# A change to a kernel

A Trainium2 kernel in raw Bass. Each change is traced through the code before it is run; then its result is given, and at the end why.

## The inputs

From the reference program:

~~~python
kernel_name = 'mk_adaln_d1_jaxref_r8_2b9be3'
~~~

The reference program's inputs, by name, type and shape:

~~~text
L0_attn_x: float32 [8, 512, 128]
L0_attn_Wq: float32 [128, 128]
L0_attn_bq: float32 [128]
L0_attn_Wk: float32 [128, 128]
L0_attn_bk: float32 [128]
L0_attn_Wv: float32 [128, 128]
L0_attn_bv: float32 [128]
L0_attn_Wp: float32 [128, 128]
L0_attn_bp: float32 [128]
L0_ffn_shared_gate: float32 [256, 128]
L0_ffn_shared_up: float32 [256, 128]
L0_ffn_shared_down: float32 [128, 256]
L0_ffn_gate_w: float32 [8, 128, 256]
L0_ffn_up_w: float32 [8, 128, 256]
L0_ffn_down_w: float32 [8, 256, 128]
L0_ffn_router_w: float32 [8, 128]
L0_ffn_routing_bias: float32 [8]
L0_c: float32 [8, 128]
L0_wmod: float32 [128, 768]
~~~

## The kernel

This version passes the check below. Parts that the changes do not touch are left out, as marked.

~~~python
from contextlib import ExitStack
import concourse.bass as bass
from concourse import mybir
ALU = mybir.AluOpType
ACT = mybir.ActivationFunctionType
AX_X = mybir.AxisListType.X
F32 = mybir.dt.float32
BF16 = mybir.dt.bfloat16
P = 128
B, T, C = 8, 512, 128
H = 16
DH = C // H
TT = T // P
HG = 4
G = H // HG
SLOTS = G * TT
E, I = 8, 256
# ... lines 18 to 24 stand in the diff
I32 = mybir.dt.int32
TOKENS = B * T
K_TOP = 2
REC = C + 2
# ... lines 29 to 32 left out
def adaln_block(nc: bass.Bass, x, Wq, bq, Wk, bk, Wv, bv, Wp, bp, sh_gate, sh_up, sh_down,
                gate_w, up_w, down_w, router_w, routing_bias, c, wmod, out):
    ctx = ExitStack()
    with ctx:
# ... lines 37 to 40 left out
        def sem(name):
            return ctx.enter_context(nc.semaphore(name))
        st_bank = [psum(f"st{i}", [P, T]) for i in range(2)]
        mx_bank = [psum(f"mx{i}", [P, 2, T]) for i in range(2)]
        pv_bank = psum("pv", [P, T])
        misc = psum("misc", [P, T])
        misc_bf = misc[:, :].bitcast(BF16)
        qs = [sb(f"qs{i}", [P, H, T], BF16) for i in range(2)]
        ks = [sb(f"ks{i}", [P, H, T], BF16) for i in range(2)]
        vs = [sb(f"vs{i}", [P, TT, H, 32]) for i in range(2)]
        pt = [sb(f"pt{i}", [P, HG, T]) for i in range(2)]
        gate_up = qs[0][:].rearrange("p h t -> p (h t)").bitcast(F32).rearrange("p (e i) -> p e i", e=E)
        down = ks[0][:].rearrange("p h t -> p (h t)").bitcast(F32)[:, 0:E * I].rearrange("p (e j c) -> p e j c", e=E, j=IC)
        scratch = [b[:].rearrange("p h t -> p (h t)") for b in pt]
        w_sgn = scratch[0][:, 0:4 * C].rearrange("p (i c) -> p i c", c=C)
# ... lines 56 to 62 stand in the diff
        alpha = sb("alpha", [P, 4])
        wT = sb("wT", [P, 4, C])
        bias_qkv = sb("bias_qkv", [P, 3])
        silu_T = sb("silu_T", [P, B])
# ... lines 67 to 69 left out
        ga_bc = sb("ga_bc", [P, B, C])
        gb_bc = sb("gb_bc", [P, B, C])
# ... lines 72 to 76 left out
        hT = sb("hT", [P, T])
        qk_f = [sb(f"qk_f{i}", [P, T]) for i in range(2)]
        qk_r = sb("qk_r", [P, T])
        qk_parts = [sb(f"qk_parts{i}", [P, PARTS, T], BF16) for i in range(2)]
        neg_max = [sb(f"neg_max{i}", [P, HG, TT]) for i in range(2)]
        m_rest = sb("m_rest", [P, HG * TT])
        m_parts = sb("m_parts", [P, PARTS, HG * TT], BF16)
        m_rows = [sb(f"m_rows{i}", [PARTS * HG * TT, P], BF16) for i in range(2)]
        y_strips = sb("y_strips", [P, T])
        y_rden = sb("y_rden", [P, TT, HG])
        y_tok = sb("y_tok", [P, TT, C])
        yT = sb("yT", [P, T])
        wp_ga = sb("wp_ga", [P, C])
# ... lines 90 to 95 stand in the diff
        router_bias = sb("router_bias", [P, E])
        shared_w = sb("shared_w", [P, 4, P])
        shared_down = sb("shared_down", [P, IC, C])
        expert_no = sb("expert_no", [P, E])
# ... lines 100 to 131 left out
        earlier = sb("earlier", [P, E, E])
# ... lines 133 to 148 left out
        odd_q, odd_k = (b[1][:].rearrange("p h t -> p (h t)").bitcast(F32) for b in (qs, ks))
# ... lines 150 to 153 left out
        unit_a = vs[0][:].rearrange("p t h d -> p (t h d)")
        unit_b = vs[1][:].rearrange("p t h d -> p (t h d)")
        xuT = [unit_a[:, i * P:(i + 1) * P] for i in range(2)]
        silu_u = [unit_a[:, 2 * P + i * I:2 * P + (i + 1) * I] for i in range(2)]
        act_u = [unit_b[:, i * I:(i + 1) * I] for i in range(2)]
# ... lines 159 to 165 stand in the diff
        w_loaded = sem("w_loaded")
        small_loaded = sem("small_loaded")
        c_loaded = sem("c_loaded")
        consts_ready = sem("consts_ready")
        setup_dve = sem("setup_dve")
        setup_pool = sem("setup_pool")
# ... lines 172 to 174 left out
        rstd1_ready = sem("rstd1_ready")
        ln1_ready = sem("ln1_ready")
        first_ready = sem("first_ready")
        rest_ready = sem("rest_ready")
# ... lines 179 to 185 stand in the diff
        h2_chain = sem("h2_chain")
        home_ready = sem("home_ready")
        sig_exp = sem("sig_exp")
        route_chain = sem("route_chain")
# ... lines 190 to 198 left out
        stack_loaded = [sem(f"stack_loaded{i}") for i in range(2)]
# ... lines 200 to 238 left out
        results_loaded = [sem(f"results_loaded{i}") for i in range(B)]
        results_added = sem("results_added")
        out_ready = sem("out_ready")
        out_chain = sem("out_chain")
# ... lines 243 to 253 stand in the diff
        silu_spread = sem("silu_spread")
        held = {e: sem(f"held_{n}") for n, e in (("sp", nc.sync.engine), ("pool", nc.gpsimd.engine), ("dve", nc.vector.engine),
                                                 ("pe", nc.tensor.engine))}
        BEFORE = ["wT", "c", "mod", "ln1_0", "q_0", "k_0", "v_0", "ln1_1", "q_1", "k_1", "shared1", "shared2", "m0"]
        AT_SLOT = [["v"], ["m1"], ["y3"], ["yT"], ["out"], ["m2"], ["y0"], ["ln1"], ["q"], ["m3"], ["h2T"], ["y1"],
                   ["lg", "m0"], ["y2"], ["k"], ["rank"]]
        STEADY = [u for slot in AT_SLOT for u in slot]
        OF_BEFORE = ("y3", "yT", "out", "h2T", "lg", "rank")
# ... lines 262 to 265 left out
        class Batch:
            def __init__(self, const, it=0):
                self.const, self.it = const, it
                self.n = 2 * it + const
                self.par = const % 2
                self.half = it + const // 2
            def plus(self, k):
                return Batch(self.const + k, self.it)
        def use(b, what):
            if b.const == -1:
                return BEFORE.index(what)
            if b.const == 0:
# ... lines 278 to 284 stand in the diff
        def batches(eng, body):
            body(B0, True, False)
            with eng.Fori(0, (B - 2) // 2) as it:
                for k in (1, 2):
                    body(Batch(k, it), False, False)
            body(B_LAST, False, True)
        def wide(b, n):
            return b.const == B - 1 and n >= SLOTS // 2
        def score_bank(b, n, hh):
            if wide(b, n) and hh >= 2:
                return mx_bank[1][:, hh % 2, :]
            return st_bank[hh % 2][:]
        def group_ahead(b, g):
            return (b, g + 2) if g + 2 < G else (b.plus(1), g + 2 - G)
        def first_part(dve, b, i, done):
            if b.const > 0:
                dve.wait_ge((q_stored, k_stored)[i], 48 * b.n)
            dve.wait_ge(misc_free, done + 1)
            dve.tensor_copy(qk_parts[i][:, 0, :], qk_f[i][:]).then_inc(first_ready, 1)
        def split_qk(eng, b, i):
            parts, f = qk_parts[i], qk_f[i]
            eng.wait_ge(first_ready, 2 * b.n + i + 1)
            if b.const > 0 or i > 0:
                eng.wait_ge(parts_ready, 2 * b.n + i)
            eng.tensor_tensor(qk_r[:], f[:], parts[:, 0, :], ALU.subtract).then_inc(rest_ready, 1)
            hold(eng, rest_ready, 4 * b.n + 2 * i + 1)
            eng.tensor_copy(parts[:, 1, :], qk_r[:]).then_inc(rest_ready, 1)
            eng.wait_ge(rest_ready, 4 * b.n + 2 * i + 2)
# ... lines 313 to 324 stand in the diff
        block = ctx.enter_context(nc.Block())
        @block.sync
        def _(sp):
            for i, w in enumerate((Wq, Wk, Wv, Wp)):
# ... lines 329 to 331 left out
            for i, v in enumerate((bq, bk, bv)):
# ... lines 333 to 336 left out
            sp.dma_start(nat[:, 0:2, :], sh_gate.rearrange("(j p) c -> p j c", p=P)).then_inc(shared_loaded, 16)
            sp.dma_start(nat[:, 2:4, :], sh_up.rearrange("(j p) c -> p j c", p=P)).then_inc(shared_loaded, 16)
            sp.dma_start(nat[:, 4:6, :], sh_down.rearrange("c (j i) -> c j i", j=IC)).then_inc(shared_loaded, 16)
            def load_x(b):
# ... lines 341 to 368 stand in the diff
                sp.dma_start(x_ep[:], x[bass.ds(b.n, 1)].rearrange("o (t p) c -> p (o t) c", p=P)).then_inc(x_ep_loaded, 16)
            load_x(B1)
            store_parts(B0)
            load_stacks(B0)
            load_x(B1.plus(1))
            store_parts(B1)
# ... lines 375 to 418 left out
            sp.wait_ge(q_stored, 48 * (B + 1))
            sp.wait_ge(k_stored, 48 * (B + 1))
        @block.gpsimd
        def _(pool):
            pool.memset(ident[:], 0.0).then_inc(setup_pool, 1)
            pool.wait_ge(setup_pool, 1)
            pool.affine_select(out=ident[:], in_=ident[:], compare_op=ALU.not_equal, fill=1.0, base=0,
                               pattern=[[-1, P]], channel_multiplier=1).then_inc(consts_ready, 1)
            pool.wait_ge(consts_ready, 1)
            pool.tensor_copy(ident_bf[:], ident[:]).then_inc(consts_ready, 1)
            pool.memset(minus_half[:], -0.5).then_inc(setup_pool, 1)
            pool.memset(ones_bf[:], 1.0).then_inc(setup_pool, 1)
            pool.wait_ge(setup_pool, 3)
            pool.affine_select(out=earlier_token[:], in_=ones_bf[:], compare_op=ALU.is_gt, fill=0.0, base=0,
                               pattern=[[1, P]], channel_multiplier=-1).then_inc(consts_ready, 1)
            pool.memset(marks[:], 0.0).then_inc(consts_ready, 1)
            pool.sem_inc(rows_free, 2)
            pool.iota(expert_no[:], pattern=[[1, E]], base=0, channel_multiplier=0,
                      allow_small_or_imprecise_dtypes=True).then_inc(consts_ready, 1)
            pool.iota(next_row[0][:], pattern=[[REGION, E]], base=0, channel_multiplier=0,
                      allow_small_or_imprecise_dtypes=True).then_inc(consts_ready, 1)
            for k in range(RING):
                pool.memset(digit[:, k:k + 1], float(E ** k)).then_inc(consts_ready, 1)
# ... lines 442 to 444 left out
            pool.iota(first_row[:], pattern=[[REGION, E]], base=0, channel_multiplier=0,
                      allow_small_or_imprecise_dtypes=True).then_inc(consts_ready, 1)
            pool.iota(unit_start[:], pattern=[[P, UNITS]], base=0, channel_multiplier=0,
                      allow_small_or_imprecise_dtypes=True).then_inc(consts_ready, 1)
            pool.affine_select(out=earlier[:], in_=ones_bf[:, 0:E * E].rearrange("p (e f) -> p e f", e=E), compare_op=ALU.is_gt,
# ... lines 450 to 456 stand in the diff
                pool.wait_ge(ve_ready, b.n + 1)
                pool.tensor_tensor(out_[:], ve[:], minus_half[:], ALU.pow).then_inc(ready, 1)
            def residual(b):
                ga = ga_bc[:, bass.ds(b.n, 1), :].rearrange("p o c -> p (o c)")
                pool.tensor_tensor(bp_ga[:], bp_bc[:], ga, ALU.mult).then_inc(bp_ga_ready, 1)
                pool.tensor_tensor(wp_ga[:], wT[:, 3, :], ga, ALU.mult).then_inc(wp_ga_ready, 1)
                pool.wait_ge(bp_ga_ready, b.n + 1)
                pool.wait_ge(x_ep_loaded, 16 * (b.n + 1))
                pool.tensor_tensor(x_ep[:], x_ep[:], bp_ga[:].unsqueeze(1).to_broadcast([P, TT, C]),
                                   ALU.add).then_inc(xres_ready, 1)
            def modulate2(b):
                pool.wait_ge(ln2_ready, TT * (b.n + 1))
                pool.tensor_tensor(ln2[:], ln2[:], cb_bc[:, bass.ds(b.n, 1), :].to_broadcast([P, TT, C]),
                                   ALU.mult).then_inc(h2_chain, 1)
                pool.wait_ge(h2_chain, b.n + 1)
                pool.wait_ge(rows_free, b.n + 1)
                for k in range(K_TOP):
                    pool.tensor_tensor(rec[b.par][:, k, :, 0:C], ln2[:],
                                       sb_bc[:, bass.ds(b.n, 1), :].to_broadcast([P, TT, C]), ALU.add).then_inc(h2_ready, 1)
                pool.tensor_copy(rec[b.par][:, :, :, C + 1], home[:]).then_inc(home_ready, 1)
                hold(pool, home_ready, 2 * b.n + 1)
                pool.tensor_scalar(home[:], home[:], float(T), None, ALU.add).then_inc(home_ready, 1)
            def scatter(b):
                hold(pool, rows_ready, b.n + 1)
                for k in range(K_TOP):
                    for t in range(TT):
                        pool.indirect_dma_start(out=routed_dram, out_offset=bass.IndirectOffsetOnAxis(ap=row_u[:, k, t:t + 1], axis=0),
                                                in_=rec[b.par][:, k, t, :], in_offset=None).then_inc(scattered, 16)
                pool.wait_ge(scattered, BATCH_ROWS * (b.n + 1))
                pool.sem_inc(rows_free, 1)
            pool.wait_ge(setup_pool, 4)
            rstd(mv1, ve1, var1_ready, rstd1, rstd1_ready, stats1_ready, B0)
# ... lines 489 to 496 stand in the diff
                if not first:
                    rstd(mv2, ve2, var2_ready, rstd2, rstd2_ready, stats2_ready, b.plus(-1))
                if not first:
                    modulate2(b.plus(-1))
                residual(b)
                if not last:
                    split_qk(pool, b.plus(2), 0)
                    split_qk(pool, b.plus(2), 1)
                if not first:
                    scatter(b.plus(-1))
            pool.wait_ge(gates_ready, 1)
# ... lines 508 to 519 left out
            for b in range(B):
                r = results[b]
                pool.wait_ge(results_loaded[b], 16 * K_TOP)
                pool.tensor_tensor(r[0], r[0], r[1], ALU.add).then_inc(results_added, 1)
# ... lines 524 to 534 stand in the diff
            act.activation(router_T[:], misc[:, B:B + E], ACT.Copy)
            act.activation(silu_T[:], misc[:, 0:B], ACT.Silu).then_inc(misc_free, 1)
            act.wait_ge(misc_full, use(AHEAD, "mod") + 1)
            act.activation(mod_T[:, 0, :], misc[:, 0:B], ACT.Identity)
            act.activation(mod_T[:, 1, :], misc[:, B:2 * B], ACT.Identity, bias=1.0).then_inc(misc_free, 1)
            act.wait_ge(misc_free, use(AHEAD, "mod") + 1)
            act.wait_ge(small_loaded, 80)
            def project_in(b, done):
                act.wait_ge(misc_full, done + 1)
                nb = b.n % B
                act.activation(hT[:], misc[:], ACT.Identity, bias=mod_T[:, 0, bass.ds(nb, 1)],
                               scale=mod_T[:, 1, bass.ds(nb, 1)]).then_inc(misc_free, 1)
            def evacuate_qk(b, i, done):
                act.wait_ge(misc_full, done + 1)
                if b.const > 0:
                    act.wait_ge(parts_ready, 2 * (b.n - 1) + i + 1)
                act.activation(qk_f[i][:], misc[:], ACT.Identity, bias=bias_qkv[:, i:i + 1]).then_inc(misc_free, 1)
            def evacuate_v(b, done):
                act.wait_ge(misc_full, done + 1)
                act.activation(vs[b.par][:, :, :, 0:DH], misc[:].rearrange("p (t h d) -> p t h d", t=TT, d=DH),
                               ACT.Copy).then_inc(misc_free, 1)
            def max_rows(b, g, done):
                act.wait_ge(misc_full, done + 1)
                if b.const > 0 or g >= 2:
                    act.wait_ge(m_row_loaded[g % 2], 16 * (2 * b.n + g // 2))
                act.activation(m_rows[g % 2][:], misc_bf[0:PARTS * HG * TT, 0:P], ACT.Copy).then_inc(misc_free, 1)
                act.wait_ge(misc_free, done + 1)
                act.dma_start(qs[b.par][MROW:MROW + PARTS, HG * g:HG * (g + 1), :].rearrange("p h (t q) -> p (h t) q", t=TT),
                              m_rows[g % 2][:]).then_inc(m_row_loaded[g % 2], 16)
            def exponentials(b, n):
                quad = SLOTS * b.n + n
                if b.const > 0 or n >= 2:
                    act.wait_ge(pv_done, quad - 1)
                for hh in range(HG):
                    act.wait_ge(st_full, HG * quad + hh + 1)
                    act.activation(pt[n % 2][:, hh, :], score_bank(b, n, hh), ACT.Exp, scale=SCALE).then_inc(exp_done, 1)
            def evacuate_y(b, g):
                act.wait_ge(pv_done, SLOTS * b.n + TT * (g + 1))
                act.activation(y_strips[:], pv_bank[:], ACT.Copy).then_inc(y_evacuated, 1)
# ... lines 574 to 576 left out
            def evacuate_h2T(b, done):
                act.wait_ge(misc_full, done + 1)
                act.activation(h2T_now[:], misc[:], ACT.Copy)
                act.activation(h2T[:, bass.ds(T * b.n, T)], misc[:], ACT.Copy).then_inc(misc_free, 1)
            def exp_minus_logits(b, done):
                act.wait_ge(misc_free, done + 1)
                act.activation(probs[:], logits[:], ACT.Exp, scale=-1.0).then_inc(sig_exp, 1)
# ... lines 584 to 592 stand in the diff
                    act.activation(dst[:, b, :], mx_bank[(b // 2) % 2][:, b % 2, k * C:(k + 1) * C], ACT.Copy,
                                   bias=1.0 if dst is cb_bc else 0.0).then_inc(bc_free_act, 1)
            project_in(B1, use(AHEAD, "ln1_1"))
            for i, w in enumerate("qk"):
                evacuate_qk(B1, i, use(AHEAD, w + "_1"))
            act.wait_ge(misc_full, use(AHEAD, "shared1") + 1)
# ... lines 599 to 605 stand in the diff
                    exponentials(b, n)
                    if n == 0 and not first:
                        evacuate_y(b.plus(-1), G - 1)
                    if n == 0 and not last:
# ... lines 610 to 618 left out
                    if n == 10 and not first:
                        evacuate_h2T(b.plus(-1), use(b, "h2T"))
# ... lines 621 to 631 left out
            def shared_silu(b, j):
# ... lines 633 to 635 left out
                act.activation(silu_s[:, j, :], mx_bank[j][:, 0, :], ACT.Silu).then_inc(s_silu, 1)
# ... lines 637 to 652 left out
            def unit_xT(u, slot):
                act.wait_ge(xuT_full, u + 1)
                act.activation(xuT[slot % 2], mx_bank[0][:, slot % 2, 0:P], ACT.Copy).then_inc(xuT_ready, 1)
# ... lines 656 to 660 left out
            def unit_y(u, slot, turn, wait):
# ... lines 662 to 664 left out
                act.activation(y_u[slot], (pv_bank, misc)[slot % 2][:, 0:C], ACT.Copy, scale=w_u[slot]).then_inc(yu_ready, 1)
# ... lines 666 to 677 left out
            with act.Fori(2, UNITS // RING - 1) as it:
                for k in range(RING):
                    unit_step(RING * it + k, k, it)
            for i in range(UNITS - RING, UNITS + 2):
# ... lines 682 to 687 stand in the diff
            dve.tensor_scalar(w_neg, w_nat[:], 0.0, None, ALU.is_lt).then_inc(setup_dve, 1)
            dve.wait_ge(setup_dve, 2)
            dve.tensor_tensor(w_sgn, w_sgn, w_neg, ALU.subtract).then_inc(setup_dve, 1)
            dve.wait_ge(setup_dve, 3)
            for i in range(4):
                dve.tensor_scalar(w_nat[:, i, :], w_sgn[:, i, :], alpha[:, i:i + 1], 1.0 / C, ALU.mult,
                                  ALU.mult).then_inc(setup_dve, 1)
# ... lines 695 to 700 left out
            def normalise(src, mv, rstd_, rstd_ready, dst, ready, b):
                dve.wait_ge(rstd_ready, b.n + 1)
                for t in range(TT):
                    dve.tensor_scalar(dst[:, t, :], src(t), mv[:, t, 0:1], rstd_[:, t:t + 1], ALU.subtract,
                                      ALU.mult).then_inc(ready, 1)
# ... lines 706 to 716 left out
            def maxima(b, g, hh, halves=(0, 1)):
                for half in halves:
                    fill = 2 * HG * (G * b.n + g) + 2 * hh + half
                    dve.wait_ge(mx_full, fill + 1)
                    dve.tensor_reduce(neg_max[g % 2][:, hh, 2 * half:2 * half + 2], mx_bank[half][:], AX_X, ALU.max,
                                      negate=True).then_inc(mx_free, 1)
            def split_max(b, g):
                grp = G * b.n + g
                nm = neg_max[g % 2][:].rearrange("p h t -> p (h t)")
                dve.wait_ge(mx_free, 2 * HG * (grp + 1))
                if b.const > 0 or g > 0:
# ... lines 728 to 736 left out
            def normalise_y(b, g, done):
                y = misc[:].rearrange("p (t s d) -> p t s d", t=TT, d=32)
                dve.wait_ge(misc_full, done + 1)
                dve.reciprocal(y_rden[:], y[:, :, :, DH]).then_inc(rden_ready, 1)
                dve.wait_ge(rden_ready, G * b.n + g + 1)
                dve.tensor_tensor(y_tok[:, :, g * 32:(g + 1) * 32].rearrange("p t (s d) -> p t s d", d=DH),
                                  y[:, :, :, 0:DH], y_rden[:].unsqueeze(3).to_broadcast([P, TT, HG, DH]),
                                  ALU.mult).then_inc(misc_free, 1)
            def residual_sum(b, done):
                dve.wait_ge(xres_ready, b.n + 1)
                dve.wait_ge(misc_full, done + 1)
                dve.tensor_tensor(x1[:, bass.ds(TT * b.n, TT), :], misc[:].rearrange("p (t c) -> p t c", t=TT), x_ep[:],
                                  ALU.add).then_inc(misc_free, 1)
                hold(dve, misc_free, done + 1)
            def add_router_bias(b, done):
                dve.wait_ge(misc_full, done + 1)
                dve.tensor_tensor(logits[:], misc[:, 0:TT * E].rearrange("p (t e) -> p t e", t=TT),
                                  router_bias[:].unsqueeze(1).to_broadcast([P, TT, E]), ALU.add).then_inc(misc_free, 1)
            def link(ins, b, step, wait=True):
                ins.then_inc(route_chain, 1)
                if wait:
                    hold(dve, route_chain, CHOOSE_STEPS * b.n + step)
            def likeliest(b):
                dve.wait_ge(sig_exp, b.n + 1)
                link(dve.tensor_scalar(probs[:], probs[:], 1.0, None, ALU.add), b, 1)
# ... lines 762 to 766 left out
            def choose(b):
                step = 2 + 2 * TT
                link(dve.tensor_copy(top_ef[:], top_e[:, :, 0:K_TOP]), b, step + 1, wait=False)
                link(dve.tensor_tensor(p_sum[:], top_p[:, :, 0], top_p[:, :, 1], ALU.add), b, step + 2)
                link(dve.reciprocal(p_rsum[:], p_sum[:]), b, step + 3)
                dve.wait_ge(rows_free, b.n + 1)
                for k in range(K_TOP):
                    dve.tensor_tensor(rec[b.par][:, k, :, C], top_p[:, :, k], p_rsum[:], ALU.mult).then_inc(weights_ready, 1)
                link(dve.tensor_tensor(chosen[:], expert_no[:].unsqueeze(1).unsqueeze(1).to_broadcast([P, K_TOP, TT, E]),
                                       top_ef[:].rearrange("p t k -> p k t").unsqueeze(3).to_broadcast([P, K_TOP, TT, E]),
                                       ALU.is_equal), b, CHOOSE_STEPS)
                dve.tensor_tensor(marks[:, 0:TT, :], chosen[:, 0], chosen[:, 1], ALU.add).then_inc(marks_ready, 1)
            def assign_rows(b, done):
                now, nxt = next_row[b.par], next_row[1 - b.par]
                dve.wait_ge(misc_full, done + 1)
                dve.tensor_tensor(place[:], misc[:, 0:TT * E].rearrange("p (t e) -> p t e", t=TT),
                                  now[:].unsqueeze(1).to_broadcast([P, TT, E]), ALU.add).then_inc(rank_chain, 1)
                dve.tensor_tensor(nxt[:], now[:], misc[:, TT * E:(TT + 1) * E], ALU.add).then_inc(misc_free, 1)
                dve.wait_ge(rank_chain, 3 * b.n + 1)
                dve.tensor_tensor(picked[:], chosen[:], place[:].unsqueeze(1).to_broadcast([P, K_TOP, TT, E]),
                                  ALU.mult).then_inc(rank_chain, 1)
                dve.wait_ge(rank_chain, 3 * b.n + 2)
                dve.tensor_reduce(row_f[:], picked[:], AX_X, ALU.add).then_inc(rank_chain, 1)
                dve.wait_ge(rank_chain, 3 * b.n + 3)
                dve.wait_ge(rows_free, b.n + 2)
# ... lines 792 to 806 stand in the diff
            stats1(B1)
            layer_norm1(B1)
            for b in range(0, B, 2):
                dve.wait_ge(bc_full, b + 1)
# ... lines 811 to 826 stand in the diff
                        maxima(*group_ahead(b, n // TT), n % TT, (0,))
                    if n == 1 and not last:
                        stats1(b.plus(2))
                    if n == 2 and not first:
# ... lines 831 to 841 left out
                    if n == 9 and not last:
                        first_part(dve, b.plus(2), 0, use(b, "q"))
                    if n == 15 and not last:
                        first_part(dve, b.plus(2), 1, use(b, "k"))
# ... lines 846 to 851 left out
                    if n == 15 and not first:
                        assign_rows(b.plus(-1), use(b, "rank"))
                    if n % TT == TT - 1 and (n < 8 or not last):
                        split_max(*group_ahead(b, n // TT))
# ... lines 856 to 862 stand in the diff
                if b >= 2:
                    dve.wait_ge(s_down, b - 1)
                dve.tensor_tensor(act_s[:, b % 2, j, :], silu_s[:, j, :], mx_bank[j][:, 1, :], ALU.mult).then_inc(s_act, 1)
            def shared_sum(b):
                dve.wait_ge(s_down, b + 1)
                dve.wait_ge(gb_ready, 1 + b // 4)
                if b >= 1:
                    dve.wait_ge(s_out, b)
                dve.tensor_tensor(gated, st_bank[b % 2][:].rearrange("p (t c) -> p t c", t=TT),
                                  gb_bc[:, b:b + 1, :].to_broadcast([P, TT, C]), ALU.mult).then_inc(s_gated, 1)
                dve.wait_ge(s_gated, b + 1)
                dve.tensor_tensor(x1[:, TT * b:TT * (b + 1), :], x1[:, TT * b:TT * (b + 1), :], gated, ALU.add).then_inc(s_out, 1)
            count = [0]
            def step(ins):
# ... lines 877 to 879 left out
            def region_tables():
# ... lines 881 to 883 left out
                step(dve.tensor_tensor(padded[:], used[:], first_row[:], ALU.subtract))
                step(dve.tensor_scalar(padded_i[:], padded[:], float(P - 1), None, ALU.add))
                shift = P.bit_length() - 1
                step(dve.tensor_scalar(padded_i[:], padded_i[:], shift, shift, ALU.logical_shift_right, ALU.logical_shift_left))
                step(dve.tensor_copy(padded[:], padded_i[:]))
                step(dve.tensor_tensor(entered[:, 0:E, :], earlier[:], padded[:].unsqueeze(1).to_broadcast([P, E, E]), ALU.mult))
                step(dve.tensor_reduce(region_end[:], entered[:, 0:E, :], AX_X, ALU.add))
                step(dve.tensor_tensor(region_end[:], region_end[:], padded[:], ALU.add))
                step(dve.tensor_scalar(skip[:], padded[:], -1.0, float(REGION), ALU.mult, ALU.add))
                step(dve.memset(skip[:, E - 1:E], float(FAR)))
                step(dve.tensor_tensor(entered[:], unit_start[:].unsqueeze(2).to_broadcast([P, UNITS, E]),
                                       region_end[:].unsqueeze(1).to_broadcast([P, UNITS, E]), ALU.is_ge))
            def unit_tables():
                step(dve.tensor_tensor(skipped[:], entered[:], skip[:].unsqueeze(1).to_broadcast([P, UNITS, E]), ALU.mult))
                step(dve.tensor_reduce(unit_f[:, 0, :], skipped[:], AX_X, ALU.add))
                step(dve.tensor_reduce(unit_f[:, 1, :], entered[:, :, 0:E - 1], AX_X, ALU.add))
                step(dve.tensor_tensor(unit_f[:, 0, :], unit_f[:, 0, :], unit_start[:], ALU.add))
                dve.tensor_scalar(unit_row[:], unit_f[:, 0, :], float(E * REGION), None, ALU.min).then_inc(tables_ready, 1)
                step(dve.tensor_tensor(digits[:], unit_f[:, 1, :].rearrange("p (g k) -> p g k", k=RING),
                                       digit[:].unsqueeze(1).to_broadcast([P, UNITS // RING, RING]), ALU.mult))
                step(dve.tensor_reduce(packed_f[:], digits[:], AX_X, ALU.add))
# ... lines 905 to 945 left out
            def unit_act(u, slot, wait):
# ... lines 947 to 949 left out
                dve.tensor_tensor(act_u[slot % 2], silu_u[slot % 2], st_bank[slot % 2][:, I:2 * I], ALU.mult).then_inc(act_ready, 1)
            def unit_actT(u, slot, wait):
# ... lines 952 to 954 left out
                dve.tensor_copy(actT_u[slot % 2], mx_bank[1][:, slot % 2, 0:I]).then_inc(actT_ready, 1)
# ... lines 956 to 971 left out
            for b in range(B):
# ... lines 973 to 975 left out
                dve.tensor_tensor(r, r, gb_bc[:, b:b + 1, :].to_broadcast([P, TT, C]), ALU.mult).then_inc(out_chain, 1)
                dve.wait_ge(out_chain, b + 1)
                dve.tensor_tensor(xb, xb, r, ALU.add).then_inc(out_ready, 1)
        @block.tensor
        def _(pe):
            def transposes(src):
                for t in range(TT):
                    last = pe.transpose(misc[:, t * P:(t + 1) * P], src(t), ident[:])
# ... lines 984 to 986 left out
            pe.wait_ge(consts_ready, 2)
            pe.wait_ge(setup_dve, 7)
            transposes(lambda i: w_nat[:, i, :]).then_inc(misc_full, 1)
            free(use(AHEAD, "c"))
            pe.wait_ge(c_loaded, 48)
            pe.transpose(misc[:, 0:B], c_nat[:], ident[0:B, 0:B])
            pe.transpose(misc[:, B:B + E], router_nat[:], ident[0:E, 0:E]).then_inc(misc_full, 1)
            free(use(AHEAD, "mod"))
# ... lines 995 to 1011 left out
            def max_T(b, g, done):
                free(done)
                hold(pe, m_split, G * b.n + g + 1)
                pe.transpose(misc_bf[0:PARTS * HG * TT, 0:P], m_parts[:].rearrange("p j m -> p (j m)"),
# ... lines 1016 to 1029 left out
            def h2_T(b, done):
                free(done)
                pe.wait_ge(h2_ready, K_TOP * b.n + 1)
                transposes(lambda t: rec[b.par][:, 0, t, 0:C]).then_inc(misc_full, 1)
# ... lines 1034 to 1039 left out
            def ranks(b, done):
# ... lines 1041 to 1043 left out
                for t in range(TT):
                    last = pe.matmul(misc[:, (t + 1) * E:(TT + 1) * E], ones_bf[:],
                                     marks[:, t:t + 1, :].to_broadcast([P, TT - t, E]), start=False, stop=True,
                                     skip_group_check=True)
                last.then_inc(misc_full, 1)
            def max_scores(b, g, hh, half):
                h = HG * g + hh
                fill = 2 * HG * (G * b.n + g) + 2 * hh + half
                if b.const > 0 or g > 0 or hh > 0:
# ... lines 1053 to 1059 stand in the diff
                h, j = HG * (n // TT) + hh, n % TT
                fill = HG * (SLOTS * b.n + n) + hh
                if wide(b, n) and hh == 2 and n == SLOTS // 2:
                    pe.wait_ge(mx_free, 2 * HG * G * B)
                elif wide(b, n):
# ... lines 1065 to 1071 stand in the diff
                quad = SLOTS * b.n + n
                pe.wait_ge(exp_done, HG * (quad + 1))
                if j == 0 and (b.const > 0 or g > 0):
                    pe.wait_ge(y_evacuated, G * b.n + g)
                for hh in range(HG):
                    last = pe.matmul(pv_bank[32 * hh:32 * (hh + 1), :], vs[b.par][:, j, HG * g + hh, :], pt[n % 2][:, hh, :],
                                     start=(j == 0), stop=(j == TT - 1))
                last.then_inc(pv_done, 1)
            ln1_T(B0, use(AHEAD, "ln1_0"))
            project(0, use(AHEAD, "q_0"))
            project(1, use(AHEAD, "k_0"))
            project_v(use(AHEAD, "v_0"))
            pe.wait_ge(silu_spread, 1)
            for b in range(B):
                if b >= 4:
                    pe.wait_ge((bc_free_dve, bc_free_act)[b % 2], 4 * (b // 2 - 1))
                pe.matmul(mx_bank[(b // 2) % 2][:, b % 2, :], silu_bc[:, b, :], wmod_sb[:, 2 * C:6 * C],
                          start=True, stop=True).then_inc(bc_full, 1)
            ln1_T(B1, use(AHEAD, "ln1_1"))
            project(0, use(AHEAD, "q_1"))
            project(1, use(AHEAD, "k_1"))
            free(use(AHEAD, "shared1"))
            pe.wait_ge(shared_loaded, 48)
            transposes(lambda i: nat[:, i, :]).then_inc(misc_full, 1)
            free(use(AHEAD, "shared2"))
            for j in range(IC):
                last = pe.transpose(misc[:, j * P:(j + 1) * P], nat[:, 4 + j, :], ident[:])
# ... lines 1099 to 1106 stand in the diff
            max_T(B0, 0, use(AHEAD, "m0"))
            def between(b, n, first, last):
                if n in (1, 5, 9):
                    max_T(b, n // 4 + 1, use(b, f"m{n // 4 + 1}"))
# ... lines 1111 to 1122 left out
                if n == 10 and not first:
                    h2_T(b.plus(-1), use(b, "h2T"))
# ... lines 1125 to 1132 left out
            def body(b, first, last):
                for n in range(SLOTS):
# ... lines 1135 to 1139 left out
                    if n == 8 and not last:
                        nb = b.plus(1)
                        pe.wait_ge(stack_loaded[nb.par], STACK_DMAS * (nb.half + 1))
# ... lines 1143 to 1162 left out
            def shared_up(b, j):
                if b >= 1:
                    pe.wait_ge(s_act, IC * (b - 1) + j + 1)
                for which in range(2):
                    last = pe.matmul(mx_bank[j][:, which, :], shared_w[:, IC * which + j, :], h2T[:, T * b:T * (b + 1)],
# ... lines 1168 to 1179 left out
            pe.wait_ge(exp_done, HG * SLOTS * B)
# ... lines 1181 to 1211 left out
            def unit_T(u, slot, turn):
                pe.wait_ge(xu_loaded[slot], 16 * (turn + 1))
                pe.transpose(mx_bank[0][:, slot % 2, 0:P], xu[slot][:, 0:C], ident[:]).then_inc(xuT_full, 1)
# ... lines 1215 to 1218 left out
            def unit_actT(u, slot):
                pe.wait_ge(act_ready, u + 1)
                for j in range(IC):
                    last = pe.transpose(mx_bank[1][:, slot % 2, j * P:(j + 1) * P], act_u[slot % 2][:, j * P:(j + 1) * P], ident[:])
# ... lines 1223 to 1275 left out
def kernel(**inputs):
# ... lines 1277 to 1281 left out
    for name in _INS:
        a = np.ascontiguousarray(inputs[name])
        arrays[name] = a
        args.append(nc.dram_tensor(name, a.shape, mybir.dt.from_np(a.dtype), kind="ExternalInput").ap())
    out = nc.dram_tensor("out", (B, T, C), F32, kind="ExternalOutput").ap()
    adaln_block(nc, *args, out)
    return run_bass_kernel_spmd(nc, [arrays], core_ids=[0]).results[0]["out"]
~~~

## The check

Each version is built for the chip and then run in the instruction-level simulator with its race detector on. The run must end, and the outputs must be finite and agree with the reference within bounds. A version can fail by a data race, a semaphore race, a deadlock, NaN or inf, wrong values, a read of memory that it has not written, or a refusal by the build. The simulator fills memory that was never written with NaN and refuses most reads of bytes that still belong to an earlier tile.

## Change 1, to the kernel above

~~~diff
--- before.py
+++ after.py
@@ -18,7 +18,9 @@
 IC = I // P
 PARTS = 3
 PROD = PARTS * PARTS * DH
-MROW = 96
+MROW = PROD
+STACK = PROD + PARTS
+ONES0 = 64
 SCALE = float(DH) ** -0.5
 EPS = 1e-5
 U32 = mybir.dt.uint32
@@ -56,7 +58,6 @@
         w_neg = scratch[0][:, 4 * C:8 * C].rearrange("p (i c) -> p i c", c=C)
         nat = scratch[0][:, 8 * C:14 * C].rearrange("p (j c) -> p j c", c=C)
         silu_bc = scratch[1][:, 0:B * P].rearrange("p (b q) -> p b q", q=P)
-        gate_sign = scratch[1][:, B * P:2 * B * P].rearrange("p (b c) -> p b c", c=C)
         ident = sb("ident", [P, P])
         ident_bf = sb("ident_bf", [P, P], BF16)
         w_nat = sb("w_nat", [P, 4, C])
@@ -90,6 +91,7 @@
         bp_ga = sb("bp_ga", [P, C])
         c_nat = sb("c_nat", [B, C])
         h2T = sb("h2T", [P, B * T])
+        gate_sign, gate_size = h2T[:, 0:B * C], h2T[:, B * C:2 * B * C]
         h2T_now = sb("h2T_now", [P, T])
         router_nat = sb("router_nat", [E, C])
         router_T = sb("router_T", [P, E])
@@ -159,7 +161,7 @@
         actT_u = [unit_b[:, (2 + i) * I:(3 + i) * I] for i in range(2)]
         results = [[(odd_q, odd_k)[b // (B // 2)][:, (2 * (b % (B // 2)) + k) * T:(2 * (b % (B // 2)) + k + 1) * T]
                     .rearrange("p (t c) -> p t c", t=TT) for k in range(K_TOP)] for b in range(B)]
-        q_dram = nc.dram_tensor("q_parts", (PARTS, DH, H, T), BF16).ap()
+        q_dram = nc.dram_tensor("q_parts", (DH, PARTS, H, T), BF16).ap()
         routed_dram = nc.dram_tensor("routed", (E * REGION + P, REC), F32).ap()
         result_dram = nc.dram_tensor("results", (K_TOP * TOKENS, C), F32).ap()
         k_dram = nc.dram_tensor("k_parts", (PARTS, DH, H, T), BF16).ap()
@@ -179,7 +181,9 @@
         parts_ready = sem("parts_ready")
         q_stored = sem("q_stored")
         k_stored = sem("k_stored")
-        stacks_cleared = [sem(f"stacks_cleared{i}") for i in range(2)]
+        key_ones = [sem(f"key_ones{i}") for i in range(2)]
+        v_ready = [sem(f"v_ready{i}") for i in range(2)]
+        first_stack_loaded = sem("first_stack_loaded")
         var1_ready = sem("var1_ready")
         var2_ready = sem("var2_ready")
         m_chain = sem("m_chain")
@@ -243,11 +247,10 @@
         pad_ready = sem("pad_ready")
         stats1_chain = sem("stats1_chain")
         stats2_chain = sem("stats2_chain")
-        v_cleared = sem("v_cleared")
+        v_cleared = [sem(f"v_cleared{i}") for i in range(2)]
         bc_full = sem("bc_full")
         bc_free_dve = sem("bc_free_dve")
         bc_free_act = sem("bc_free_act")
-        keys_cleared = sem("keys_cleared")
         gate_chain = sem("gate_chain")
         gates_ready = sem("gates_ready")
         gb_ready = sem("gb_ready")
@@ -278,7 +281,7 @@
                 return len(BEFORE) + FIRST.index(what)
             steady = len(BEFORE) + len(FIRST) + (b.n - 1) * len(STEADY)
             return steady + (LAST if b.const == B - 1 else STEADY).index(what)
-        STACK_DMAS = 16 * (1 + PARTS)
+        STACK_DMAS = 16 * 2 * PARTS
         BATCH_ROWS = 16 * K_TOP * TT
         CHOOSE_STEPS = 2 + 2 * TT + 3 + 1
         AHEAD, B0, B1, B_LAST = Batch(-1), Batch(0), Batch(1), Batch(B - 1)
@@ -313,12 +316,11 @@
             eng.tensor_tensor(parts[:, 2, :], qk_r[:], parts[:, 1, :], ALU.subtract).then_inc(parts_ready, 1)
         two_ones = 1.0 + 0x3F80 * 2.0 ** -23
         def fill_fixed(eng, i):
-            eng.memset(vs[i][:], 0.0).then_inc(v_cleared, 1)
-            eng.wait_ge(v_cleared, i + 1)
-            eng.memset(vs[i][:, :, :, DH], 1.0).then_inc(stacks_cleared[i], 1)
-            eng.wait_ge(stacks_cleared[i], 2)
-            eng.wait_ge(keys_cleared, i + 1)
-            eng.memset(ks[i][MROW:MROW + PARTS].rearrange("p h t -> p (h t)").bitcast(F32), two_ones).then_inc(stacks_cleared[i], 1)
+            eng.memset(ks[i][ONES0:ONES0 + 32].rearrange("p h t -> p (h t)").bitcast(F32), two_ones).then_inc(key_ones[i], 1)
+            eng.wait_ge(key_ones[i], 1)
+            eng.memset(vs[i][:], 0.0).then_inc(v_cleared[i], 1)
+            eng.wait_ge(v_cleared[i], 1)
+            eng.memset(vs[i][:, :, :, DH], 1.0).then_inc(v_ready[i], 1)
         def hold(eng, sem_, value):
             eng.wait_ge(sem_, value)
             eng.sem_inc(held[eng.engine], 1)
@@ -341,28 +343,39 @@
                 sp.wait_ge(ln1_ready, TT * b.n)
                 sp.dma_start(x_in[:], x[bass.ds(b.n % B, 1)].rearrange("o (t p) c -> p (o t) c", p=P)).then_inc(x_in_loaded, 16)
             def store_parts(b):
-                for i, (parts, dram, stored) in enumerate(((qk_parts[0], q_dram, q_stored), (qk_parts[1], k_dram, k_stored))):
+                for i, (parts, dram, stored) in enumerate(((qk_parts[0], q_dram.rearrange("d i h t -> i d h t"), q_stored), (qk_parts[1], k_dram, k_stored))):
                     if b.const > 0:
                         before = b.plus(-1)
                         hold(sp, stack_loaded[before.par], STACK_DMAS * (before.half + 1))
+                        if b.const == 1:
+                            sp.wait_ge(first_stack_loaded, STACK_DMAS)
                     sp.wait_ge(parts_ready, 2 * b.n + i + 1)
                     for j in range(PARTS):
                         sp.dma_start(dram[j].rearrange("d h t -> h d t"), parts[:, j, :]).then_inc(stored, 16)
+            def stack_rows(b, heads, loaded):
+                for j in range(PARTS):
+                    r = j * PARTS * DH
+                    sp.dma_start(qs[b.par][r:r + PARTS * DH, heads, :], q_dram.rearrange("d i h t -> (d i) h t")[:, heads, :]
+                                 ).then_inc(loaded, 16)
+                for j in range(PARTS):
+                    r = j * PARTS * DH
+                    if b.const == 0 and j == 0:
+                        sp.wait_ge(k_stored, 48)
+                    sp.dma_start(ks[b.par][r:r + PARTS * DH, heads, :],
+                                 k_dram[j][:, heads, :].unsqueeze(1).to_broadcast([DH, PARTS, heads.stop - heads.start, T])
+                                 ).then_inc(loaded, 16)
             def load_stacks(b):
                 if b.const >= 2:
                     hold(sp, pv_done, SLOTS * (b.n - 1))
                 else:
-                    sp.wait_ge(stacks_cleared[b.par], 3)
+                    sp.wait_ge(key_ones[b.par], 1)
                 sp.wait_ge(q_stored, 48 * (b.n + 1))
-                sp.wait_ge(k_stored, 48 * (b.n + 1))
-                sp.dma_start(qs[b.par][0:PROD],
-                             q_dram.rearrange("i d h t -> (i d) (h t)").unsqueeze(0).to_broadcast([PARTS, PARTS * DH, H * T])
-                             ).then_inc(stack_loaded[b.par], 16)
-                for j in range(PARTS):
-                    r = j * PARTS * DH
-                    sp.dma_start(ks[b.par][r:r + PARTS * DH],
-                                 k_dram[j].rearrange("d h t -> d (h t)").unsqueeze(0).to_broadcast([PARTS, DH, H * T])
-                                 ).then_inc(stack_loaded[b.par], 16)
+                if b.const == 0:
+                    stack_rows(b, slice(0, HG), first_stack_loaded)
+                    stack_rows(b, slice(HG, H), stack_loaded[0])
+                else:
+                    sp.wait_ge(k_stored, 48 * (b.n + 1))
+                    stack_rows(b, slice(0, H), stack_loaded[b.par])
             def load_x_again(b):
                 if b.const > 0:
                     sp.wait_ge(stats2_ready, TT * b.n)
@@ -450,7 +463,8 @@
                                fill=0.0, base=0, pattern=[[1, E], [-1, E]], channel_multiplier=0).then_inc(consts_ready, 1)
             pool.iota(home[:], pattern=[[TOKENS, K_TOP], [P, TT]], base=0, channel_multiplier=1,
                       allow_small_or_imprecise_dtypes=True).then_inc(setup_pool, 1)
-            pool.memset(qs[0][:].rearrange("p h t -> p (h t)").bitcast(F32), 0.0).then_inc(stacks_cleared[0], 1)
+            pool.wait_ge(setup_pool, 4)
+            fill_fixed(pool, 1)
             def rstd(mv, ve, ve_ready, out_, ready, stats_ready, b):
                 hold(pool, stats_ready, TT * (b.n + 1))
                 pool.tensor_scalar(ve[:], mv[:, :, 1], EPS, None, ALU.add).then_inc(ve_ready, 1)
@@ -489,8 +503,22 @@
             pool.wait_ge(misc_free, use(AHEAD, "c") + 1)
             pool.tensor_copy(silu_bc, silu_T[:].unsqueeze(2).to_broadcast([P, B, P])).then_inc(silu_spread, 1)
             rstd(mv1, ve1, var1_ready, rstd1, rstd1_ready, stats1_ready, B1)
-            pool.memset(qs[1][:].rearrange("p h t -> p (h t)").bitcast(F32), 0.0).then_inc(stacks_cleared[1], 1)
-            fill_fixed(pool, 1)
+            def gate_attention():
+                rows = ga_bc[:].rearrange("p b c -> p (b c)")
+                pool.wait_ge(bc_free_dve, 2 * B)
+                pool.wait_ge(bc_free_act, 2 * B)
+                pool.tensor_scalar(gate_sign, rows, 0.0, 2.0, ALU.is_ge, ALU.mult).then_inc(gate_chain, 1)
+                pool.wait_ge(gate_chain, 1)
+                pool.tensor_scalar(gate_sign, gate_sign, -1.0, None, ALU.add).then_inc(gate_chain, 1)
+                pool.wait_ge(gate_chain, 2)
+                pool.tensor_tensor(gate_size, rows, gate_sign, ALU.mult).then_inc(gate_chain, 1)
+                pool.wait_ge(gate_chain, 3)
+                pool.tensor_scalar(gate_size, gate_size, 0.25, None, ALU.max).then_inc(gate_chain, 1)
+                pool.wait_ge(gate_chain, 4)
+                pool.tensor_tensor(rows, gate_size, gate_sign, ALU.mult).then_inc(gates_ready, 1)
+            gate_attention()
+            split_qk(pool, B1, 0)
+            split_qk(pool, B1, 1)
             def body(b, first, last):
                 if not last:
                     rstd(mv1, ve1, var1_ready, rstd1, rstd1_ready, stats1_ready, b.plus(2))
@@ -524,11 +552,6 @@
         @block.scalar
         def _(act):
             act.dma_start(wmod_sb[:], wmod).then_inc(c_loaded, 16)
-            def clear_keys(i):
-                act.activation(ks[i][:].rearrange("p h t -> p (h t)").bitcast(F32), ident[:, 0:1].to_broadcast([P, H * T // 2]),
-                               ACT.Copy, scale=0.0).then_inc(keys_cleared, 1)
-            act.wait_ge(consts_ready, 1)
-            clear_keys(0)
             act.wait_ge(misc_full, use(AHEAD, "wT") + 1)
             act.activation(wT[:].rearrange("p i c -> p (i c)"), misc[:], ACT.Copy).then_inc(misc_free, 1)
             act.wait_ge(misc_full, use(AHEAD, "c") + 1)
@@ -584,9 +607,8 @@
             project_in(B0, use(AHEAD, "ln1_0"))
             for i, w in enumerate("qk"):
                 evacuate_qk(B0, i, use(AHEAD, w + "_0"))
-            act.wait_ge(stacks_cleared[0], 3)
+            act.wait_ge(v_ready[0], 1)
             evacuate_v(B0, use(AHEAD, "v_0"))
-            clear_keys(1)
             for b in range(1, B, 2):
                 act.wait_ge(bc_full, b + 1)
                 for k, dst in enumerate((ga_bc, sb_bc, cb_bc, gb_bc)):
@@ -599,7 +621,7 @@
             act.activation(shared_w[:].rearrange("p j i -> p (j i)"), misc[:], ACT.Copy).then_inc(misc_free, 1)
             act.wait_ge(misc_full, use(AHEAD, "shared2") + 1)
             act.activation(shared_down[:].rearrange("p j c -> p (j c)"), misc[:, 0:IC * C], ACT.Copy).then_inc(misc_free, 1)
-            act.wait_ge(stacks_cleared[1], 3)
+            act.wait_ge(v_ready[1], 1)
             max_rows(B0, 0, use(AHEAD, "m0"))
             def body(b, first, last):
                 for n in range(SLOTS):
@@ -682,6 +704,7 @@
                 unit_step(i, i % RING, i // RING, has_silu=i < UNITS, has_xT=i + 1 < UNITS)
         @block.vector
         def _(dve):
+            fill_fixed(dve, 0)
             dve.wait_ge(w_loaded, 64)
             dve.tensor_reduce(alpha[:], w_nat[:], AX_X, ALU.add, apply_absolute_value=True).then_inc(setup_dve, 1)
             dve.tensor_scalar(w_sgn, w_nat[:], 0.0, None, ALU.is_gt)
@@ -792,15 +815,14 @@
                 dve.tensor_copy(row_u[:], row_f[:]).then_inc(rows_ready, 1)
             def gate(rows, sign, step, ready):
                 dve.tensor_scalar(sign, rows, 0.0, 2.0, ALU.is_ge, ALU.mult).then_inc(gate_chain, 1)
-                dve.wait_ge(gate_chain, 3 * step + 1)
+                dve.wait_ge(gate_chain, 3 * step + 5)
                 dve.scalar_tensor_tensor(rows, rows, -1.0, rows, ALU.mult, ALU.max).then_inc(gate_chain, 1)
-                dve.wait_ge(gate_chain, 3 * step + 2)
+                dve.wait_ge(gate_chain, 3 * step + 6)
                 dve.tensor_scalar(rows, rows, 0.25, None, ALU.max).then_inc(gate_chain, 1)
-                dve.wait_ge(gate_chain, 3 * step + 3)
+                dve.wait_ge(gate_chain, 3 * step + 7)
                 dve.scalar_tensor_tensor(rows, sign, -1.0, rows, ALU.add, ALU.mult).then_inc(ready, 1)
             stats1(B0)
             layer_norm1(B0)
-            fill_fixed(dve, 0)
             for i, w in enumerate("qk"):
                 first_part(dve, B0, i, use(AHEAD, w + "_0"))
                 split_qk(dve, B0, i)
@@ -811,16 +833,13 @@
                 for k, dst in enumerate((ga_bc, sb_bc, cb_bc, gb_bc)):
                     dve.tensor_scalar(dst[:, b, :], mx_bank[(b // 2) % 2][:, b % 2, k * C:(k + 1) * C],
                                       1.0 if dst is cb_bc else 0.0, None, ALU.add).then_inc(bc_free_dve, 1)
-            dve.wait_ge(bc_free_dve, 2 * B)
-            dve.wait_ge(bc_free_act, 2 * B)
-            gate(ga_bc[:], gate_sign, 0, gates_ready)
-            for i, w in enumerate("qk"):
-                first_part(dve, B1, i, use(AHEAD, w + "_1"))
-                split_qk(dve, B1, i)
             for g in range(2):
                 for hh in range(HG):
                     maxima(B0, g, hh)
                 split_max(B0, g)
+                if g == 0:
+                    for i, w in enumerate("qk"):
+                        first_part(dve, B1, i, use(AHEAD, w + "_1"))
             def body(b, first, last):
                 for n in range(SLOTS):
                     if n < 8 or not last:
@@ -856,7 +875,7 @@
                     if n in (9, 11) and last:
                         half = (n - 9) // 2
                         dve.wait_ge(parts_ready, 2 * B)
-                        gate(gb_bc[:, 4 * half:4 * half + 4, :], qk_f[half][:].rearrange("p (b c) -> p b c", c=C), 1 + half, gb_ready)
+                        gate(gb_bc[:, 4 * half:4 * half + 4, :], qk_f[half][:].rearrange("p (b c) -> p b c", c=C), half, gb_ready)
             batches(dve, body)
             def shared_act(b, j):
                 dve.wait_ge(s_silu, IC * b + j + 1)
@@ -1053,7 +1072,7 @@
                     pe.wait_ge(mx_free, fill - 1)
                 for t in range(2):
                     q0 = (2 * half + t) * P
-                    last = pe.matmul(mx_bank[half][:, t, :], qs[b.par][0:MROW, h, q0:q0 + P], ks[b.par][0:MROW, h, :],
+                    last = pe.matmul(mx_bank[half][:, t, :], qs[b.par][0:PROD, h, q0:q0 + P], ks[b.par][0:PROD, h, :],
                                      start=True, stop=True)
                 last.then_inc(mx_full, 1)
             def scores(b, n, hh):
@@ -1065,7 +1084,7 @@
                     pe.wait_ge(exp_done, fill - HG + 1 + (n == SLOTS // 2 and hh < 2) * 2)
                 elif b.const > 0 or n > 0 or hh >= 2:
                     pe.wait_ge(exp_done, fill - 1)
-                pe.matmul(score_bank(b, n, hh), ks[b.par][:, h, j * P:(j + 1) * P], qs[b.par][:, h, :],
+                pe.matmul(score_bank(b, n, hh), ks[b.par][0:STACK, h, j * P:(j + 1) * P], qs[b.par][0:STACK, h, :],
                           start=True, stop=True).then_inc(st_full, 1)
             def products(b, n):
                 g, j = n // TT, n % TT
@@ -1099,8 +1118,11 @@
             last.then_inc(misc_full, 1)
             pe.wait_ge(bc_free_act, 2 * B)
             pe.wait_ge(bc_free_dve, 2 * B)
-            pe.wait_ge(stack_loaded[0], STACK_DMAS)
             for g in range(2):
+                if g == 0:
+                    pe.wait_ge(first_stack_loaded, STACK_DMAS)
+                else:
+                    pe.wait_ge(stack_loaded[0], STACK_DMAS)
                 for hh in range(HG):
                     for half in range(2):
                         max_scores(B0, g, hh, half)
~~~

### Trace

1. Hunks in order, no judgement.
- Constants: PROD = 3·3·8 = 72, MROW 96→72, STACK = 75, ONES0 = 64.
- `gate_sign` leaves `pt[1]`; `gate_sign, gate_size` become slices of `h2T`. `q_dram` becomes (DH, PARTS, H, T).
- Semaphores: `stacks_cleared`, `keys_cleared` go; `key_ones`, `v_ready`, `first_stack_loaded` come; `v_cleared` becomes a pair.
- `STACK_DMAS` 64→96. `fill_fixed` rewritten, `qs`/`ks` clears removed.
- SP: `store_parts`, `stack_rows`, `load_stacks`, batch 0 in two loads.
- Pool: `fill_fixed(pool, 1)` moved, `gate_attention`, `split_qk` for B1. ACT: `clear_keys` removed, waits on `v_ready`. DVE: `fill_fixed(dve, 0)` first, gate of `ga_bc` and B1 split removed, `first_part(B1)` after group 0, `gate` numbers shifted.
- PE: contraction rows 0:72 and 0:75, waits per group.

2. Do the q and k rows still pair? qs row j·24 + r holds row r of "(d i)", so d = r//3, part i = r%3. ks row j·24 + r comes from `k_dram[j][:, heads, :].unsqueeze(1).to_broadcast([DH, PARTS, ...])`, so d = r//3, part j. Row 24+7 = 31 gives q part 1, d 2, against k part 1, d 2. Every (i, j, d) occurs once in 72 rows. Element counts agree too: for the first load 24·4·512 against 8·3·4·512. The partition dimension of the SBUF side is one leading 24, and the DRAM side carries the zero step, which a source may have.

3. Does the store match? `q_dram.rearrange("d i h t -> i d h t")[j]` is [d, h, t] with a strided d; then "h d t" takes 128 rows in order h·8+d, the same order as for k. Each destination element is named once.

4. Which bytes do `scores` read? Rows 0:75. Rows 0..71 come from the stack loads. qs rows 72..74 come from `act.dma_start(qs[b.par][MROW:MROW + PARTS, ...])`, whose wait on PE's side is unchanged. ks rows 72..74 come from the memset of rows 64..95 with `two_ones`, bits 0x3F803F80, two bf16 ones. Rows 64..71 are overwritten by the load j = 2 (48..71). Is that overwrite ordered? `sp.wait_ge(key_ones[b.par], 1)` precedes both the B0 and the B1 loads; later stack loads wait for `pv_done` and do not rewrite rows 72..74. `max_scores` reads 0:72, all loaded. Rows 75..127 are read by no printed matmul before the buffers take weights, so the removed zeros are not needed. The memset starts at partition 64 and spans 32, a plain quadrant.

5. Load counts. `stack_rows` issues 3 + 3 DMAs, 96 increments. B0: `first_stack_loaded` = 96, `stack_loaded[0]` = 96. B2 has half 1, so 192 is awaited, and B2 adds 96. B1: `stack_loaded[1]` = 96; B7, half 3, 384. All are full totals, so no partial value is read as completion. PE waits `first_stack_loaded` before heads 0..3, then `stack_loaded[0]` before group 1, hence also before any `scores`.

6. DRAM reuse. `store_parts(B1)` overwrites q_dram after `stack_loaded[0]` ≥ 96 and `first_stack_loaded` ≥ 96, so both halves have read. B0's k loads are preceded by `sp.wait_ge(k_stored, 48)`, its q loads by `q_stored` 48. B1's loads wait for 96 on both.

7. Is the V fill ordered? vs[0]: zero, wait `v_cleared[0]`, ones, `v_ready[0]`; ACT waits on it before `evacuate_v(B0)`. vs[1]: ACT waits `v_ready[1]` before the bodies. PE's product reads follow `exp_done`, raised by ACT afterwards, so the ones column is covered as well. The waits on `stacks_cleared` all went with its definition in the printed code.

8. Gate numbers. Pool raises `gate_chain` four times: the two sign steps, size and max; its last instruction raises `gates_ready`. DVE's gate at step 0 raises 5, 6, 7 and waits 5, 6, 7; step 1 waits 8, 9, 10. Can DVE's increments meet Pool's waits? DVE first waits `parts_ready` 2·B = 16, which needs Pool's splits, issued after `pool.wait_ge(gate_chain, 4)`. No. Values: (ge·2) − 1 gives ±1, size = |x|, max 0.25, times sign: the same result as `gate`.

9. DVE lost its waits for `bc_free_act`. It later reads `gb_bc` rows that ACT wrote. The path is ACT → `bc_free_act` 16 → Pool → `parts_ready` → DVE's wait for 16. The path holds. Pool's own reads of `sb_bc`/`cb_bc` follow `pool.wait_ge(bc_free_act, 2 * B)` and the DVE counterpart. Each counter receives 4 batches × 4 = 16 = 2B.

10. Scratch in `h2T`: 2·1024 columns of 4096. The first writer of real data is `evacuate_h2T(B0)` in body B1; it waits for PE's `h2_T`, which waits `h2_ready` from `modulate2` on Pool, after `gates_ready` 1 was awaited. That closes write-after-read through the semaphore rather than by issue order. `ga_bc` is read by `residual` only after `pool.wait_ge(gates_ready, 1)`, which stands before the batches.

11. The B1 split on Pool. `first_ready` 3 comes from DVE's `first_part(B1, 0)`. `parts_ready` ≥ 2 means DVE has finished reading `qk_r`. `rest_ready` was raised four times by DVE before that, so Pool's 5, 6 and 7, 8 are its own. B2 then waits `first_ready` 5, `parts_ready` 4, `rest_ready` 9, consistent. Pool's ordinary elementwise reads stay in each core's own partitions, and waits stand between dependent steps anyway. No operand of `gate_attention` is in PSUM.

12. Is there a cycle? DVE's `first_part(B1)` needs ACT's `evacuate_qk(B1)`, before ACT's wait for m0, and `q_stored` 48, `k_stored` 48, from `store_parts(B0)`. Of the stack loads, PE's group 0 needs only B0's first; it also needs DVE's maxima of group 0, issued before `first_part`. Group 1 needs DVE's maxima, after `first_part`. PE's `max_T(B0, 0)` needs `split_max(B0, 0)`, already issued before `first_part`. Pool's gate needs the broadcasts, which need `silu_spread`, issued earlier on Pool; its `rstd(B1)` needs `stats1(B1)`, ahead of the broadcasts on DVE. SP's `store_parts(B1)` needs Pool's split, which needs nothing SP issues later; `load_x(B2)` is already issued. `residual(B0)` comes after the split, so its `x_ep` load may follow. No cycle is found in the printed lines; SP's lines 375 to 418 are omitted and unchanged.

13. `clear_keys` gone: its wait for `consts_ready` on ACT guarded only the read of `ident` there. `pt[1]` still holds `silu_bc`; exponentials into it need `st_full` from matmuls after those that read it, and matmuls complete in program order. Semaphores grow by 4 − 1 net, 7 new against 4 removed, and SBUF does not grow.

14. Weighing: no fault was found. The riskiest new access is the 75-row read of `ks`, whose ones rows rest on the memset of 64..95; `sp.wait_ge(key_ones[b.par], 1)` closes it. Next is the `h2T` scratch, closed by `h2_ready`. The residual risk lies in omitted lines and in the builder's view of split DMA shapes. The forecast is that the version passes.

Verdict before the run: it passes the check (chance of passing: 87 in 100).

### Result

The version passed the check. It also gave the right result on a Trainium2 chip.

## Why change 1 passed

A near version failed with a data race:

~~~text
RaceCondition: Serialization hazard (Pool instruction with Q7 core 4 writing SBUF partitions 64-79 then Pool instruction with Q7 core 0 writing SBUF partitions 64-79): the earlier instruction is Pool instruction #28 and engine Pool is only synchronized with Pool instructions through #23 when the current instruction issues; two Q7 cores both reading, or both writing, the same 16 SBUF partitions at the same time can corrupt data and hang the Pool engine (seen on trn2 hardware). Make the Pool engine wait for the earlier instruction's completion before it issues the current one.
Earlier instruction:
[cut]
~~~

From that version to this one:

~~~diff
--- before.py
+++ after.py
@@ -318,4 +318,5 @@
         def fill_fixed(eng, i):
             eng.memset(ks[i][ONES0:ONES0 + 32].rearrange("p h t -> p (h t)").bitcast(F32), two_ones).then_inc(key_ones[i], 1)
+            eng.wait_ge(key_ones[i], 1)
             eng.memset(vs[i][:], 0.0).then_inc(v_cleared[i], 1)
             eng.wait_ge(v_cleared[i], 1)
@@ -463,4 +464,5 @@
             pool.iota(home[:], pattern=[[TOKENS, K_TOP], [P, TT]], base=0, channel_multiplier=1,
                       allow_small_or_imprecise_dtypes=True).then_inc(setup_pool, 1)
+            pool.wait_ge(setup_pool, 4)
             fill_fixed(pool, 1)
             def rstd(mv, ve, ve_ready, out_, ready, stats_ready, b):
~~~

The riskiest place is `fill_fixed(pool, 1)`, whose first memset starts at partition 64. By the settled rule, a Pool compute instruction counts its cores from the operand's start partition. So core 0 writes 64-79 there, while in a full-height Pool instruction core 4 owns 64-79. The message states that two cores writing the same 16 partitions at once can corrupt data and hang Pool; the Trainium skill says in its GPSIMD reference that consecutive Pool instructions are no barrier between cores.

`pool.wait_ge(setup_pool, 4)` closes the entry. The four increments come from the `ident`, `minus_half` and `ones_bf` memsets and the `home` iota, the last printed instruction before the call. The near version lacks that wait, and its message names core 4 and then core 0 on 64-79; instruction #28 is likely the `home` iota, though the count cannot be formed from the printed lines.

`eng.wait_ge(key_ones[i], 1)` closes the exit: the full-height memset of `vs[1]` has core 4 write 64-79 after core 0 did. The near version lacks this wait too. That reverse pair is not the one reported, and no run of a version lacking only this wait is shown.

The trace in hindsight. The forecast was right. The pass is supported by steps 2, 5, 6, 8 and 12, whose recounts hold: 72 paired rows, 96 increments per load set, `gate_chain` 4 and then 5 to 10, no cycle. The trace did not reach the place where the change could most easily break. Step 4 calls the memset of rows 64..95 "a plain quadrant", and step 7 follows the order of the zeros and the ones in `vs[0]` and only ACT's wait for `vs[1]`, so neither asks which Q7 core writes 64-79 before and after it. Step 11 speaks of each core's own partitions only for the split, whose operands start at 0. The run settles the doubt about the split DMA shapes, and the steps that leaned on omitted SP lines.

To carry over. When a change puts on Pool a compute instruction whose operand starts at a partition other than 0, map cores to partitions for it and for its Pool neighbours, and look for a completion wait on both sides wherever the maps differ.
